# A change to a kernel

A Trainium2 kernel in Tile for eight cores. Each change is traced through the code before it is run; then its result is given, and at the end why.

## The inputs

From the reference program:

~~~python
kernel_name = 'mk_xattn_seq_d2_seqx_r8_cdd753'
~~~

The reference program's inputs, by name, type and shape, before any split over the cores:

~~~text
x: bfloat16 [8, 128, 256]
ctx_2048: bfloat16 [8, 128, 256]
L0_xattn_ln1_w: bfloat16 [256]
L0_xattn_ln1_b: bfloat16 [256]
L0_xattn_ln2_w: bfloat16 [256]
L0_xattn_ln2_b: bfloat16 [256]
L0_xattn_maa_x: bfloat16 [256]
L0_xattn_maa_w1: bfloat16 [256, 160]
L0_xattn_maa_w2: bfloat16 [5, 32, 256]
L0_xattn_maa_stack: bfloat16 [5, 256]
L0_xattn_time_decay: bfloat16 [256]
L0_xattn_decay_w1: bfloat16 [256, 64]
L0_xattn_decay_w2: bfloat16 [64, 256]
L0_xattn_faaaa: bfloat16 [32, 8]
L0_xattn_Wr: bfloat16 [256, 256]
L0_xattn_Wk: bfloat16 [256, 256]
L0_xattn_Wv: bfloat16 [256, 256]
L0_xattn_Wg: bfloat16 [256, 256]
L0_xattn_Wo: bfloat16 [256, 256]
L0_xattn_gn_w: bfloat16 [256]
L0_xattn_gn_b: bfloat16 [256]
L0_xattn_ffn_maa_k: bfloat16 [256]
L0_xattn_ffn_maa_r: bfloat16 [256]
L0_xattn_ffn_Wk: bfloat16 [256, 256]
L0_xattn_ffn_Wr: bfloat16 [256, 256]
L0_xattn_ffn_Wv: bfloat16 [256, 256]
L1_xattn_Wqkv0: bfloat16 [3072, 128]
L1_xattn_Wqkv1: bfloat16 [3072, 128]
L1_xattn_Winj0: bfloat16 [3072, 128]
L1_xattn_Winj1: bfloat16 [3072, 128]
L1_xattn_Wo: bfloat16 [128, 1024]
L1_xattn_bo: bfloat16 [128]
L1_xattn_r_w_bias: bfloat16 [16, 64]
~~~

## The kernel

This version passes the check below. Lines that stand in the diff are not repeated here, as marked.

~~~python
from concourse import mybir
import concourse.bass as bass
from concourse.masks import make_identity
AF = mybir.ActivationFunctionType
ALU = mybir.AluOpType
AX = mybir.AxisListType
BF = mybir.dt.bfloat16
FH = mybir.dt.float16
F32 = mybir.dt.float32
ET = mybir.EngineType
def input_shard_spec():
    c = ("core_a", "core_b", "hbm")
    return {"x": (c, None, None), "ctx_2048": (c, None, None)}
def kernel(tc, ins, outs):
    with tc.sbuf_pool(name="sb", bufs=1) as sb, tc.psum_pool(name="ps", bufs=1) as ps:
        with tc.manual_schedule(engines={ET.PE, ET.Activation, ET.DVE, ET.Pool, ET.SP}):
            _body(tc, ins, outs, sb, ps)
def _body(tc, ins, outs, sb, ps):
    nc = tc.nc
    ins = {k: v[tuple(slice(None) for _ in v.shape)] for k, v in ins.items()}
    P0 = "L0_xattn_"
    P1 = "L1_xattn_"
# ... lines 23 to 29 stand in the diff
    def mms(lst, start=True, stop=True):
        n = len(lst)
        for i, (o, l, r) in enumerate(lst):
            mm(o, l, r, start and i == 0, stop and i == n - 1)
    def v2(ap):
        return ap.rearrange("p (a t) -> p a t", a=2)
    xin = ins["x"][0]
    ctx = ins["ctx_2048"][0]
    def load_vec(eng, name, src, n):
        t = T([128, n], BF, name)
        with nc.allow_non_contiguous_dma(reason="small vector"):
            eng.dma_start(out=t[:], in_=src.rearrange("(a p) -> p a", p=128))
        return t
    def load_T(name, src):
        r, c = src.shape
# ... lines 45 to 51 stand in the diff
    SP.dma_start(out=x[:], in_=xin)
    mw1 = T([128, 2, 160], BF, "mw1")
# ... lines 54 to 80 stand in the diff
    WvT = load_T("WvT", ins[P0 + "Wv"])
# ... lines 82 to 87 stand in the diff
    tdec = load_vec(G, "tdec", ins[P0 + "time_decay"], 2)
    s0 = T([128, 2, 8], BF, "s0")
# ... lines 90 to 166 stand in the diff
    mms([(pw[:, 0:128], dw1[:, e, :], cur[e]) for e in range(2)], stop=False)
    def feat(pf, WT, src, start, stop):
        mms([(pf[:, o * 128:(o + 1) * 128], WT[:, e, o * 128:(o + 1) * 128], src[e]) for o in range(2) for e in range(2)], start, stop)
    xm = {}
    def pm_mm(f, b):
        pm = bank(b, f"pm{f}")
        l = []
        for e in range(2):
            o = pm[:, e * 128:(e + 1) * 128]
            if f < 4:
                l.append((o, w2A[:, f, e * 128:(e + 1) * 128], xA[:]))
            l.append((o, w2B[:, f, e * 128:(e + 1) * 128], xB[:]))
        mms(l)
        return pm
    def xm_tt(f, pm):
# ... lines 182 to 217 stand in the diff
        mms([(pv[:, d * 128:(d + 1) * 128], sel[:, dh * 4 + d, :], vT[:, Ti, :]) for d in range(4)])
        return pv
    pv0 = vexp(0, 0)
    pm3 = pm_mm(3, 2)
    prT = bank(7, "prT")
    feat(prT, WrT, cur, True, False)
    pv1 = vexp(1, 3)
    V.tensor_tensor(ae[0][:, 0:4, 1:128], pv0[:].rearrange("p (d t) -> p d t", d=4)[:, :, 0:127],
                    kT[:, 0:1, 0:127].to_broadcast([128, 4, 127]), ALU.mult)
    xm_tt(3, pm3)
    ve = {}
    def ve_copy(c, pv):
        ve[c] = T([128, 4, 128], BF, f"ve{c}")
        A.copy(ve[c][:], pv[:].rearrange("p (d t) -> p d t", d=4))
    def ae_tt(eng, c):
        Ti, dh = c // 2, c % 2
# ... lines 234 to 247 stand in the diff
    def scan(c):
        Ti, dh = c // 2, c % 2
        S[c] = T([128, 4, 128], BF, f"S{c}")
        V.tensor_tensor_scan(S[c][:].rearrange("p a b -> p (a b)"), wext[Ti][:].rearrange("p a b -> p (a b)"),
                             ae[Ti][:, dh * 4:dh * 4 + 4, :].rearrange("p a b -> p (a b)"), 0.0, ALU.mult, ALU.add)
# ... lines 253 to 336 stand in the diff
    rwf = T([128, 8], F32, "rwf")
# ... lines 338 to 392 stand in the diff
        l = []
        for w in range(2):
# ... lines 395 to 416 stand in the diff
    def qk_z(p):
        l = []
        for w in range(2):
# ... lines 420 to 436 stand in the diff
            for par in range(2):
                r0 = par * 64
                mm(s1b[p][par][:, it * 256:(it + 1) * 256], qT[p][r0:r0 + 64, it * 128:(it + 1) * 128], kT1[p][r0:r0 + 64, :], it == 0, it == 1)
    def maxes(p):
# ... lines 441 to 454 stand in the diff
                mm(s2b[p][par][:, jt * 256:(jt + 1) * 256], kT1[p][r0:r0 + 64, jt * 128:(jt + 1) * 128], qT[p][r0:r0 + 64, :], jt == 0)
        for par in range(2):
            r0 = par * 64
            mm(v2(s2b[p][par][:]), hot[r0:r0 + 64, :],
               mT[p][r0:r0 + 64].rearrange("p a b -> p (a b)")[:, None, :].to_broadcast([64, 2, 256]), stop=True)
    def exps(p):
        for par in range(2):
# ... lines 462 to 468 stand in the diff
            for it in range(2):
                o = (it * 2 + par) * 65
                for jt in range(2):
                    mm(po[p][:, o:o + 65], Pt[h][:, jt, it * 128:(it + 1) * 128], v1[:, jt, h, :], n == 0, n == 7)
                    n += 1
    def norm(p):
        ov = po[p][:, 0:260].rearrange("p (g d) -> p g d", d=65)
# ... lines 476 to 535 stand in the diff
            V.tensor_scalar(yh[:, it, :], py[:, it * 128:(it + 1) * 128], mv3[:, it, 0:1], rs3[:, it:it + 1], ALU.subtract, ALU.mult)
            PE.transpose(pyt[:, it, :], yh[:, it, :], idh[:])
        V.tensor_copy(mine[:].rearrange("p (a b) -> p a b", a=2), pyt[:])
        cc.remote_dma_broadcast_einops(every[:], mine[:], remote_sem=recv, repeat="R p f -> S p R f")
        cc.wait_inc(recv, 16, acquire=[every[:]])
    SP.dma_start(out=outs[0][:].rearrange("b p l -> p b l"), in_=every[:])
~~~

## The check

Each version is built for the chip and then run in the instruction-level simulator with its race detector on. The run must end, and the outputs must be finite and agree with the reference within bounds. A version can fail by a data race, a semaphore race, a deadlock, NaN or inf, wrong values, a read of memory that it has not written, or a refusal by the build. The simulator fills memory that was never written with NaN and refuses most reads of bytes that still belong to an earlier tile. Tile gives a tile its slot at its first write; tiles of one tag take their slots in the order in which the code first writes them, while other ready work may be reordered; a deadlock over slots is found when the kernel is built.

## Change 1, to the kernel above

~~~diff
--- before.py
+++ after.py
@@ -23,7 +23,8 @@
     V, A, G, PE, SP = nc.vector, nc.scalar, nc.gpsimd, nc.tensor, nc.sync
     def T(shape, dt, name):
         return sb.tile(shape, dt, name=name)
-    def bank(i, name, shape=(128, 512), dt=F32):
+    def bank(i, name, shape=None, dt=F32):
+        shape = shape or (128, 512)
         return ps.tile(list(shape), dt, name=name, tag=f"b{i}")
     def mm(o, l, r, start=False, stop=False):
         PE.matmul(o, l, r, start=start, stop=stop, skip_group_check=True)
@@ -45,7 +46,12 @@
         t = T([128, c // 128, r], BF, name)
         SP.dma_start_transpose(t[:], src)
         return t
-    A.preload_act_table(AF.Sqrt)
+    dmy = T([128, 512], BF, "dmy")
+    V.memset(dmy[:], 0.0)
+    def fill(t, n, cols=512):
+        for _ in range(n):
+            mm(t[:, 0:cols], dmy[:, 0:128], dmy[:, 0:cols], True, True)
+    A.preload_act_table(AF.Abs_reciprocal_sqrt)
     idf = T([128, 128], F32, "idf")
     make_identity(nc, idf[:])
     x = T([128, 256], BF, "x")
@@ -54,27 +60,37 @@
     A.dma_start(out=mw1[:], in_=ins[P0 + "maa_w1"].rearrange("(a p) c -> p a c", p=128))
     ln1w = load_vec(SP, "ln1w", ins[P0 + "ln1_w"], 2)
     ln1b = load_vec(A, "ln1b", ins[P0 + "ln1_b"], 2)
-    mx_x = load_vec(A, "mx_x", ins[P0 + "maa_x"], 2)
+    mx_x = load_vec(G, "mx_x", ins[P0 + "maa_x"], 2)
+    prev1 = load_vec(G, "prev1", ctx[1], 2)
     w2f = T([128, 256], BF, "w2f")
-    A.dma_start(out=w2f[:], in_=ins[P0 + "maa_w2"][0:4].flatten_outer_dims())
-    prev1 = load_vec(G, "prev1", ctx[1], 2)
+    G.dma_start(out=w2f[:], in_=ins[P0 + "maa_w2"][0:4].flatten_outer_dims())
     eps = T([128, 1], F32, "eps")
     V.memset(eps[:], 1e-5)
+    xB = T([128, 128], FH, "xB")
+    V.memset(xB[:], 0.0)
+    V.memset(xB[32:33, :], 1.0)
+    hsel = T([128, 16], BF, "hsel")
+    with nc.allow_low_precision(reason="exact 0/1"):
+        V.tensor_reduce(hsel[:], idf[:].rearrange("p (h d) -> p h d", d=8), AX.X, ALU.add)
+    blk = T([128, 128], BF, "blk")
+    V.tensor_copy(blk[:].rearrange("p (h d) -> p h d", d=8), hsel[:, :, None].to_broadcast([128, 16, 8]))
+    idb = T([128, 128], BF, "idb")
+    V.tensor_copy(idb[:], idf[:])
+    idh = T([128, 128], FH, "idh")
+    V.tensor_copy(idh[:], idf[:])
     w2B = T([128, 5, 256], BF, "w2B")
     V.memset(w2B[:], 0.0)
-    A.dma_start(out=w2B[0:32, 4, :], in_=ins[P0 + "maa_w2"][4])
-    A.dma_start(out=w2B[32:33, :, :], in_=ins[P0 + "maa_stack"].rearrange("(o f) e -> o f e", o=1))
+    msk = T([128, 4], F32, "msk")
+    V.tensor_reduce(msk[:], idf[:].rearrange("p (f c) -> p f c", f=4), AX.X, ALU.add)
+    R = T([128, 1032], BF, "R")
+    A.activation(R[:, 0:1024].rearrange("p (d m) -> p d m", d=8), blk[:, None, :].to_broadcast([128, 8, 128]), AF.Copy, scale=-0.125)
+    sel = T([128, 8, 128], BF, "sel")
+    A.activation(sel[:].rearrange("p d (h k) -> p d h k", k=8),
+                 idb[:].rearrange("p (h d) -> p d h", d=8)[:, :, :, None].to_broadcast([128, 8, 16, 8]), AF.Copy)
     dw1 = T([128, 2, 128], BF, "dw1")
     V.memset(dw1[:, :, 64:128], 0.0)
     dw2 = T([128, 256], BF, "dw2")
     V.memset(dw2[64:128, :], 0.0)
-    xB = T([128, 128], FH, "xB")
-    V.memset(xB[:], 0.0)
-    V.memset(xB[32:33, :], 1.0)
-    mB = T([128, 2, 256], FH, "mB")
-    mA = T([128, 2, 256], FH, "mA")
-    V.memset(mA[:, :, 160:256], 0.0)
-    V.memset(mB[:, :, 160:256], 0.0)
     wext = [T([128, 4, 128], F32, f"wext{i}") for i in range(2)]
     for i in range(2):
         V.memset(wext[i][:, :, 0:1], 0.0)
@@ -82,6 +98,8 @@
     WkT = load_T("WkT", ins[P0 + "Wk"])
     WrT = load_T("WrT", ins[P0 + "Wr"])
     WgT = load_T("WgT", ins[P0 + "Wg"])
+    G.dma_start(out=w2B[0:32, 4, :], in_=ins[P0 + "maa_w2"][4])
+    G.dma_start(out=w2B[32:33, :, :], in_=ins[P0 + "maa_stack"].rearrange("(o f) e -> o f e", o=1))
     with nc.allow_non_contiguous_dma(reason="small rows"):
         G.dma_start(out=dw1[:, :, 0:64], in_=ins[P0 + "decay_w1"].rearrange("(a p) c -> p a c", p=128))
     G.dma_start(out=dw2[0:64, :], in_=ins[P0 + "decay_w2"])
@@ -90,77 +108,61 @@
     with nc.allow_non_contiguous_dma(reason="state"):
         G.dma_start(out=s0[:], in_=ctx[2:10, :].flatten().rearrange("(T p d) -> p T d", p=128, d=8))
     uvec = load_vec(G, "uvec", ins[P0 + "faaaa"].flatten(), 2)
-    gnw = T([128, 256], BF, "gnw")
-    G.dma_start(out=gnw[:], in_=ins[P0 + "gn_w"].rearrange("(o f) -> o f", o=1).to_broadcast([128, 256]))
-    gnb = T([128, 256], BF, "gnb")
-    G.dma_start(out=gnb[:], in_=ins[P0 + "gn_b"].rearrange("(o f) -> o f", o=1).to_broadcast([128, 256]))
+    gnw = load_vec(G, "gnw", ins[P0 + "gn_w"], 2)
+    gnb = load_vec(G, "gnb", ins[P0 + "gn_b"], 2)
     WoT = load_T("WoT", ins[P0 + "Wo"])
     FkT = load_T("FkT", ins[P0 + "ffn_Wk"])
+    fmk = load_vec(SP, "fmk", ins[P0 + "ffn_maa_k"], 2)
     FrT = load_T("FrT", ins[P0 + "ffn_Wr"])
+    fmr = load_vec(SP, "fmr", ins[P0 + "ffn_maa_r"], 2)
+    u = T([128, 256], BF, "u")
+    SP.dma_start(out=u[:], in_=ctx)
     FvT = load_T("FvT", ins[P0 + "ffn_Wv"])
-    fmk = load_vec(SP, "fmk", ins[P0 + "ffn_maa_k"], 2)
-    fmr = load_vec(SP, "fmr", ins[P0 + "ffn_maa_r"], 2)
     ln2w = load_vec(SP, "ln2w", ins[P0 + "ln2_w"], 2)
     ln2b = load_vec(SP, "ln2b", ins[P0 + "ln2_b"], 2)
     prev0 = load_vec(SP, "prev0", ctx[0], 2)
-    u = T([128, 256], BF, "u")
-    SP.dma_start(out=u[:], in_=ctx)
     rwb = load_vec(SP, "rwb", ins[P1 + "r_w_bias"].flatten(), 8)
     bo = load_vec(SP, "bo", ins[P1 + "bo"], 1)
     Wi = [load_T(f"Wi{c}", ins[P1 + f"Winj{c}"]) for c in range(2)]
     Wq = [load_T(f"Wq{c}", ins[P1 + f"Wqkv{c}"]) for c in range(2)]
     W1oT = load_T("W1oT", ins[P1 + "Wo"])
-    idb = T([128, 128], BF, "idb")
-    V.tensor_copy(idb[:], idf[:])
-    idh = T([128, 128], FH, "idh")
-    V.tensor_copy(idh[:], idf[:])
-    msk = T([128, 4], F32, "msk")
-    V.tensor_reduce(msk[:], idf[:].rearrange("p (f c) -> p f c", f=4), AX.X, ALU.add)
-    hsel = T([128, 16], BF, "hsel")
-    with nc.allow_low_precision(reason="exact 0/1"):
-        V.tensor_reduce(hsel[:], idf[:].rearrange("p (h d) -> p h d", d=8), AX.X, ALU.add)
-    blk = T([128, 128], BF, "blk")
-    V.tensor_copy(blk[:].rearrange("p (h d) -> p h d", d=8), hsel[:, :, None].to_broadcast([128, 16, 8]))
+    pt = bank(0, "pt")
+    fill(pt, 7)
     st = T([128, 6], F32, "st")
     mv = T([128, 2], F32, "mv")
-    sd = T([128, 1], F32, "sd")
     rs = T([128, 1], F32, "rs")
+    V.tensor_scalar(R[:].rearrange("p (d r) -> p d r", r=129)[:, :, 0:128].rearrange("p d (h e) -> p d h e", e=8)[:, :, :, 0],
+                    hsel[:, None, :].to_broadcast([128, 8, 16]), 0.875, None, ALU.mult)
     V.bn_stats(st[:], x[:])
     V.bn_aggr(mv[:], st[:])
-    A.activation(sd[:], mv[:, 1:2], AF.Sqrt, bias=eps[:])
-    A.preload_act_table(AF.Exp)
-    lnw = T([128, 2], F32, "lnw")
-    V.tensor_copy(lnw[:], ln1w[:])
-    mxf = T([128, 2, 2], F32, "mxf")
-    V.tensor_copy(mxf[:, 0, :], mx_x[:])
-    V.tensor_scalar(mxf[:, 1, :], mx_x[:], -1.0, 1.0, ALU.mult, ALU.add)
-    V.reciprocal(rs[:], sd[:])
+    A.activation(rs[:], mv[:, 1:2], AF.Abs_reciprocal_sqrt, bias=eps[:])
+    bc = T([128, 128], BF, "bc")
+    V.scalar_tensor_tensor(bc[:], blk[:], -0.125, idb[:], ALU.mult, ALU.add)
     xh = T([128, 256], FH, "xh")
     V.tensor_scalar(xh[:], x[:], mv[:, 0:1], rs[:], ALU.subtract, ALU.mult)
+    mxf = T([128, 2], F32, "mxf")
+    V.tensor_copy(mxf[:], mx_x[:])
     xe = T([128, 2, 130], FH, "xe")
     V.tensor_copy(xe[:, :, 1], prev1[:])
-    w2A = T([128, 4, 256], BF, "w2A")
+    mB = T([128, 2, 160], FH, "mB")
     for e in range(2):
-        A.activation(mB[:, e, 0:160], mw1[:, e, :], AF.Copy, scale=mxf[:, 0, e:e + 1])
-    pt = bank(0, "pt")
+        A.activation(mB[:, e, :], mw1[:, e, :], AF.Copy, scale=mxf[:, e:e + 1])
+    A.preload_act_table(AF.Exp)
     mms([(pt[:, e * 128:(e + 1) * 128], xh[:, e * 128:(e + 1) * 128], idh[:]) for e in range(2)])
-    V.tensor_scalar(xe[:, 1, 2:130], pt[:, 128:256], ln1w[:, 1:2], ln1b[:, 1:2], ALU.mult, ALU.add)
-    A.activation(xe[:, 0, 2:130], pt[:, 0:128], AF.Identity, bias=ln1b[:, 0:1], scale=lnw[:, 0:1])
-    V.tensor_tensor(mA[:, :, 0:160], mw1[:], mB[:, :, 0:160], ALU.subtract)
+    for e in range(2):
+        V.tensor_scalar(xe[:, e, 2:130], pt[:, e * 128:(e + 1) * 128], ln1w[:, e:e + 1], ln1b[:, e:e + 1], ALU.mult, ALU.add)
     cur = [xe[:, e, 2:130] for e in range(2)]
-    prv = [xe[:, e, 1:129] for e in range(2)]
     sx = T([128, 2, 128], FH, "sx")
     V.tensor_tensor(sx[:], xe[:, :, 1:129], xe[:, :, 2:130], ALU.subtract)
     pl = bank(1, "pl")
-    l = []
-    for o in range(2):
-        for e in range(2):
-            l.append((pl[:, o * 128:(o + 1) * 128], mA[:, e, o * 128:(o + 1) * 128], cur[e]))
-            l.append((pl[:, o * 128:(o + 1) * 128], mB[:, e, o * 128:(o + 1) * 128], prv[e]))
-    mms(l)
+    fill(pl, 2, 256)
+    ln = [(pl[0:(128, 32)[o], o * 128:(o + 1) * 128], w_[:, e, o * 128:min(160, o * 128 + 128)], s_[e])
+          for w_, s_ in ((mw1, cur), (mB, [sx[:, 0, :], sx[:, 1, :]])) for o in range(2) for e in range(2)]
+    mms(ln)
     xA = T([128, 128], FH, "xA")
     A.activation(xA[:], pl[:, 0:128], AF.Tanh)
     A.activation(xB[0:32, :], pl[0:32, 128:256], AF.Tanh)
+    w2A = T([128, 4, 256], BF, "w2A")
     for f in (1, 2, 0, 3):
         V.tensor_scalar(w2A[:, f, :], w2f[:], msk[:, f:f + 1], None, ALU.mult)
     pw = bank(0, "pw")
@@ -182,36 +184,33 @@
         t = T([128, 2, 128], FH, f"xm{f}")
         V.tensor_tensor(t[:], v2(pm[:, 0:256]), sx[:], ALU.mult)
         xm[f] = [t[:, e, :] for e in range(2)]
+    pvT = bank(5, "pvT")
+    feat(pvT, WvT, cur, True, False)
     pm1 = pm_mm(1, 2)
     pm2 = pm_mm(2, 3)
-    pvT = bank(5, "pvT")
-    feat(pvT, WvT, cur, True, False)
+    pm0 = pm_mm(0, 4)
     xm_tt(1, pm1)
     xm_tt(2, pm2)
+    xm_tt(0, pm0)
+    ae = [T([128, 8, 128], BF, f"ae{i}") for i in range(2)]
+    for i in range(2):
+        V.tensor_copy(ae[i][:, :, 0], s0[:, i, :])
     mms([(pw[:, 0:128], dw1[:, e, :], xm[1][e]) for e in range(2)], start=False)
     dwT = T([128, 128], FH, "dwT")
     A.activation(dwT[:], pw[:, 0:128], AF.Tanh)
-    pm0 = pm_mm(0, 4)
     feat(pvT, WvT, xm[2], False, True)
     vT = T([128, 2, 128], FH, "vT")
     A.copy(vT[:], v2(pvT[:, 0:256]))
-    xm_tt(0, pm0)
     pw2 = bank(1, "pw2")
     mms([(pw2[:, i * 128:(i + 1) * 128], dw2[:, i * 128:(i + 1) * 128], dwT[:]) for i in range(2)])
     e1 = T([128, 2, 128], F32, "e1")
     A.activation(e1[:, 0, :], pw2[:, 0:128], AF.Exp, bias=tdec[:, 0:1])
-    sel = T([128, 8, 128], BF, "sel")
-    V.tensor_copy(sel[:].rearrange("p d (h k) -> p d h k", k=8),
-                  idb[:].rearrange("p (h d) -> p d h", d=8)[:, :, :, None].to_broadcast([128, 8, 16, 8]))
     pkT = bank(6, "pkT")
     feat(pkT, WkT, cur, True, False)
     feat(pkT, WkT, xm[0], False, True)
     A.activation(wext[0][:, :, 1:128], e1[:, 0:1, 0:127].to_broadcast([128, 4, 127]), AF.Exp, scale=-1.0)
     kT = T([128, 2, 128], FH, "kT")
     V.tensor_copy(kT[:], v2(pkT[:, 0:256]))
-    ae = [T([128, 8, 128], BF, f"ae{i}") for i in range(2)]
-    for i in range(2):
-        V.tensor_copy(ae[i][:, :, 0], s0[:, i, :])
     def vexp(c, b):
         Ti, dh = c // 2, c % 2
         pv = bank(b, f"pv{c}")
@@ -234,14 +233,14 @@
         eng.tensor_tensor(ae[Ti][:, dh * 4:dh * 4 + 4, 1:128], ve[c][:, :, 0:127],
                           kT[:, Ti:Ti + 1, 0:127].to_broadcast([128, 4, 127]), ALU.mult)
     ve_copy(1, pv1)
+    pm4 = pm_mm(4, 4)
     feat(prT, WrT, xm[3], False, True)
-    pm4 = pm_mm(4, 4)
+    pv2 = vexp(2, 5)
+    pv3 = vexp(3, 0)
     rT = T([128, 2, 128], BF, "rT")
     A.copy(rT[:], v2(prT[:, 0:256]))
-    pv2 = vexp(2, 5)
-    pv3 = vexp(3, 0)
+    ve_copy(2, pv2)
     A.activation(e1[:, 1, :], pw2[:, 128:256], AF.Exp, bias=tdec[:, 1:2])
-    ve_copy(2, pv2)
     A.activation(wext[1][:, :, 1:128], e1[:, 1:2, 0:127].to_broadcast([128, 4, 127]), AF.Exp, scale=-1.0)
     S = {}
     pr = {}
@@ -253,84 +252,93 @@
     def prod(c):
         pr[c] = T([128, 4, 128], BF, f"pr{c}")
         V.tensor_tensor(pr[c][:], S[c][:], rT[:, c // 2:c // 2 + 1, :].to_broadcast([128, 4, 128]), ALU.mult)
-    R = T([128, 1032], BF, "R")
-    patt = bank(6, "patt")
+    patt = [bank(6 + i, f"patt{i}") for i in range(2)]
     def red(c):
         Ti, dh = c // 2, c % 2
         for d in range(4):
             o = (dh * 4 + d) * 128
-            mm(patt[:, Ti * 128:(Ti + 1) * 128], pr[c][:, d, :], R[:, o:o + 128], start=(c == 0 and d == 0))
+            mm(patt[Ti][:, 0:128], pr[c][:, d, :], R[:, o:o + 128], start=False, stop=(dh == 1 and d == 3))
+    blkU = T([128, 2, 128], BF, "blkU")
+    for i in range(2):
+        G.tensor_scalar(blkU[:, i, :], blk[:], uvec[:, i:i + 1], None, ALU.mult)
+    lnw2 = T([128, 2], F32, "lnw2")
+    mxs = []
+    for p in range(8):
+        m = T([128, 2, 128], BF, f"mx{p}")
+        G.memset(m[:], 0.0)
+        mxs.append(m)
+    v1 = T([128, 2, 16, 65], FH, "v1")
+    G.memset(v1[:, :, :, 64:65], 1.0)
+    hot = T([128, 128], BF, "hot")
+    G.memset(hot[:], 0.0)
+    G.memset(hot[0:1, :], 1.0)
+    G.memset(hot[64:65, :], 1.0)
+    gnf = T([128, 2, 2], F32, "gnf")
+    G.tensor_scalar(gnf[:, 0, :], gnw[:], 0.5, None, ALU.mult)
+    G.tensor_scalar(gnf[:, 1, :], gnb[:], 0.5, None, ALU.mult)
     scan(0)
     ae_tt(V, 1)
     xm_tt(4, pm4)
-    V.tensor_scalar(R[:, 0:1024].rearrange("p (d m) -> p d m", d=8), blk[:, None, :].to_broadcast([128, 8, 128]), -0.125, None, ALU.mult)
-    V.tensor_scalar(R[:].rearrange("p (d r) -> p d r", r=129)[:, :, 0:128].rearrange("p d (h e) -> p d h e", e=8)[:, :, :, 0],
-                    hsel[:, None, :].to_broadcast([128, 8, 16]), 0.875, None, ALU.mult)
-    prod(0)
-    scan(1)
     pg = bank(2, "pg")
-    mms([(pg[:, 0:256], cur[e], WgT[:, e, :]) for e in range(2)] + [(pg[:, 0:256], xm[4][e], WgT[:, e, :]) for e in range(2)])
+    feat(pg, WgT, cur, True, False)
+    feat(pg, WgT, xm[4], False, True)
     ve_copy(3, pv3)
-    th = T([128, 256], F32, "th")
-    A.activation(th[:], pg[:, 0:256], AF.Tanh, scale=0.5)
-    yg = T([128, 256], F32, "yg")
-    A.copy(yg[:], pg[:, 0:256])
-    A.preload_act_table(AF.Sqrt)
-    red(0)
-    blkU = T([128, 2, 128], BF, "blkU")
-    for i in range(2):
-        G.tensor_scalar(blkU[:, i, :], blk[:], uvec[:, i:i + 1], None, ALU.mult)
-    bc = T([128, 128], BF, "bc")
-    V.scalar_tensor_tensor(bc[:], blk[:], -0.125, idb[:], ALU.mult, ALU.add)
     ae_tt(G, 2)
     rk = T([128, 2, 128], BF, "rk")
     G.tensor_tensor(rk[:], rT[:], kT[:], ALU.mult)
     ae_tt(G, 3)
-    pc = bank(7, "pc")
+    th = T([128, 256], F32, "th")
+    A.activation(th[:], pg[:, 0:256], AF.Tanh, scale=0.5)
+    A.preload_act_table(AF.Abs_reciprocal_sqrt)
+    prod(0)
+    scan(1)
+    pc = bank(3, "pc")
     mms([(pc[:, i * 128:(i + 1) * 128], blkU[:, i, :], rk[:, i, :]) for i in range(2)])
-    prod(1)
-    scan(2)
-    red(1)
     cx = T([128, 2, 128], FH, "cx")
     A.copy(cx[:], v2(pc[:, 0:256]))
     cv = T([128, 2, 128], BF, "cv")
     G.tensor_tensor(cv[:], cx[:], vT[:], ALU.mult)
-    g2 = T([128, 256], F32, "g2")
-    V.scalar_tensor_tensor(g2[:], th[:], 1.0, yg[:], ALU.add, ALU.mult)
+    pn = [bank((0, 5)[i], f"pn{i}") for i in range(2)]
+    g2T = T([128, 2, 128], FH, "g2T")
+    V.scalar_tensor_tensor(g2T[:].rearrange("p a b -> p (a b)"), th[:], 1.0, pg[:, 0:256], ALU.add, ALU.mult)
+    prod(1)
+    scan(2)
+    for i in range(2):
+        mm(patt[i][:, 0:128], cv[:, i, :], bc[:], start=True)
+    red(0)
+    red(1)
+    WoW = [T([128, 2, 256], FH, f"WoW{i}") for i in range(2)]
+    for i in range(2):
+        for e in range(2):
+            A.activation(WoW[i][:, e, :], WoT[:, e, :], AF.Copy, scale=gnf[:, i, e:e + 1])
+    px1 = bank(1, "px1")
+    mms([(px1[:, 0:256], idb[:], x[:])] + [(px1[:, 0:256], g2T[:, e, :], WoW[1][:, e, :]) for e in range(2)], stop=False)
     prod(2)
     scan(3)
+    sq = T([128, 2, 128], F32, "sq")
+    vs = T([128, 2, 16], F32, "vs")
+    rg = T([128, 2, 16], F32, "rg")
+    nrm = T([128, 2, 128], FH, "nrm")
+    agT = T([128, 2, 128], FH, "agT")
+    def gn_a(i):
+        A.activation(sq[:, i, :], patt[i][:, 0:128], AF.Square)
+        V.tensor_reduce(vs[:, i, :], sq[:, i, :].rearrange("p (h d) -> p h d", d=8), AX.X, ALU.add)
+        A.activation(rg[:, i, :], vs[:, i, :], AF.Abs_reciprocal_sqrt, bias=eps[:], scale=0.125)
+    def gn_b(i):
+        V.tensor_tensor(nrm[:, i, :].rearrange("p (h d) -> p h d", d=8), patt[i][:, 0:128].rearrange("p (h d) -> p h d", d=8),
+                        rg[:, i, :, None].to_broadcast([128, 16, 8]), ALU.mult)
+        mm(pn[i][:, 0:128], nrm[:, i, :], idh[:], True, True)
+    def gn_c(i):
+        V.tensor_tensor(agT[:, i, :], pn[i][:, 0:128], g2T[:, i, :], ALU.mult)
+        mm(px1[:, 0:256], agT[:, i, :], WoW[0][:, i, :], stop=(i == 1))
+    fill(pn[0], 3)
     red(2)
-    for i in range(2):
-        mm(patt[:, i * 128:(i + 1) * 128], cv[:, i, :], bc[:])
-    gw = T([128, 256], F32, "gw")
-    V.scalar_tensor_tensor(gw[:], g2[:], 0.5, gnw[:], ALU.mult, ALU.mult)
-    gb = T([128, 256], FH, "gb")
     prod(3)
-    red(3)
-    V.scalar_tensor_tensor(gb[:], g2[:], 0.5, gnb[:], ALU.mult, ALU.mult)
-    px1 = bank(1, "px1")
-    mm(px1[:, 0:256], idb[:], x[:], start=True)
-    pagt = bank(0, "pagt")
-    mms([(pagt[:, e * 128:(e + 1) * 128], gb[:, e * 128:(e + 1) * 128], idh[:]) for e in range(2)], stop=False)
-    sq = T([128, 256], F32, "sq")
-    A.activation(sq[:], patt[:, 0:256], AF.Square)
-    vs = T([128, 32], F32, "vs")
-    V.tensor_reduce(vs[:], sq[:].rearrange("p (h d) -> p h d", d=8), AX.X, ALU.add)
-    sdg = T([128, 32], F32, "sdg")
-    A.activation(sdg[:], vs[:], AF.Sqrt, bias=eps[:], scale=0.125)
-    ag0 = T([128, 256], F32, "ag0")
-    V.tensor_tensor(ag0[:], patt[:, 0:256], gw[:], ALU.mult)
-    rg = T([128, 32], F32, "rg")
-    V.reciprocal(rg[:], sdg[:])
-    ag = T([128, 256], FH, "ag")
-    V.tensor_tensor(ag[:].rearrange("p (h d) -> p h d", d=8), ag0[:].rearrange("p (h d) -> p h d", d=8),
-                    rg[:, :, None].to_broadcast([128, 32, 8]), ALU.mult)
-    mms([(pagt[:, e * 128:(e + 1) * 128], ag[:, e * 128:(e + 1) * 128], idh[:]) for e in range(2)], start=False)
-    agT = T([128, 2, 128], FH, "agT")
-    A.copy(agT[:, 0, :], pagt[:, 0:128])
-    V.tensor_copy(agT[:, 1, :], pagt[:, 128:256])
-    mms([(px1[:, 0:256], agT[:, e, :], WoT[:, e, :]) for e in range(2)], start=False)
-    lnw2 = T([128, 2], F32, "lnw2")
+    fk = [T([128, 2, 256], FH, f"fk{i}") for i in range(2)]
+    fr = [T([128, 2, 256], FH, f"fr{i}") for i in range(2)]
+    fmf = T([128, 2, 2], F32, "fmf")
+    G.tensor_copy(fmf[:, 0, :], fmk[:])
+    G.tensor_copy(fmf[:, 1, :], fmr[:])
     G.tensor_copy(lnw2[:], ln2w[:])
     xe2 = T([128, 2, 130], FH, "xe2")
     G.tensor_copy(xe2[:, :, 1], prev0[:])
@@ -338,55 +346,23 @@
     G.tensor_scalar(rwf[:], rwb[:], 0.125, None, ALU.mult)
     bof = T([128, 1], F32, "bof")
     G.tensor_copy(bof[:], bo[:])
-    fk = [T([128, 2, 256], FH, f"fk{i}") for i in range(2)]
-    fr = [T([128, 2, 256], FH, f"fr{i}") for i in range(2)]
-    for (AB, W_, m_) in ((fk, FkT, fmk), (fr, FrT, fmr)):
+    for j, (AB, W_) in enumerate(((fk, FkT), (fr, FrT))):
         for e in range(2):
-            G.tensor_scalar(AB[1][:, e, :], W_[:, e, :], m_[:, e:e + 1], None, ALU.mult)
+            A.activation(AB[1][:, e, :], W_[:, e, :], AF.Copy, scale=fmf[:, j, e:e + 1])
         G.tensor_tensor(AB[0][:], W_[:], AB[1][:], ALU.subtract)
-    mxs = []
-    for p in range(8):
-        m = T([128, 2, 128], BF, f"mx{p}")
-        G.memset(m[:], 0.0)
-        mxs.append(m)
-    v1 = T([128, 2, 16, 65], FH, "v1")
-    G.memset(v1[:, :, :, 64:65], 1.0)
+    A.activation(sq[:, 0, :], patt[0][:, 0:128], AF.Square)
+    red(3)
+    A.activation(sq[:, 1, :], patt[1][:, 0:128], AF.Square)
+    for i in range(2):
+        V.tensor_reduce(vs[:, i, :], sq[:, i, :].rearrange("p (h d) -> p h d", d=8), AX.X, ALU.add)
+        A.activation(rg[:, i, :], vs[:, i, :], AF.Abs_reciprocal_sqrt, bias=eps[:], scale=0.125)
+    fill(pn[0], 2)
+    gn_b(0)
+    gn_b(1)
+    gn_c(0)
+    gn_c(1)
     def uc(c):
         return u[:, c * 128:(c + 1) * 128]
-    st2 = T([128, 6], F32, "st2")
-    mv2 = T([128, 2], F32, "mv2")
-    sd2 = T([128, 1], F32, "sd2")
-    rs2 = T([128, 1], F32, "rs2")
-    V.bn_stats(st2[:], px1[:, 0:256])
-    V.bn_aggr(mv2[:], st2[:])
-    A.activation(sd2[:], mv2[:, 1:2], AF.Sqrt, bias=eps[:])
-    A.preload_act_table(AF.Exp)
-    V.reciprocal(rs2[:], sd2[:])
-    xh2 = T([128, 256], FH, "xh2")
-    V.tensor_scalar(xh2[:], px1[:, 0:256], mv2[:, 0:1], rs2[:], ALU.subtract, ALU.mult)
-    pt2 = bank(2, "pt2")
-    mms([(pt2[:, e * 128:(e + 1) * 128], xh2[:, e * 128:(e + 1) * 128], idh[:]) for e in range(2)])
-    V.tensor_scalar(xe2[:, 0, 2:130], pt2[:, 0:128], ln2w[:, 0:1], ln2b[:, 0:1], ALU.mult, ALU.add)
-    A.activation(xe2[:, 1, 2:130], pt2[:, 128:256], AF.Identity, bias=ln2b[:, 1:2], scale=lnw2[:, 1:2])
-    cur2 = [xe2[:, e, 2:130] for e in range(2)]
-    prv2 = [xe2[:, e, 1:129] for e in range(2)]
-    pk = bank(3, "pk")
-    l = []
-    for o in range(2):
-        for e in range(2):
-            l.append((pk[:, o * 128:(o + 1) * 128], fk[0][:, e, o * 128:(o + 1) * 128], cur2[e]))
-            l.append((pk[:, o * 128:(o + 1) * 128], fk[1][:, e, o * 128:(o + 1) * 128], prv2[e]))
-    mms(l)
-    prr = bank(5, "prr")
-    mms([(prr[:, 0:256], cur2[e], fr[0][:, e, :]) for e in range(2)] + [(prr[:, 0:256], prv2[e], fr[1][:, e, :]) for e in range(2)])
-    r1 = T([128, 2, 128], FH, "r1")
-    V.tensor_scalar(r1[:], v2(pk[:, 0:256]), 0.0, 0.7071067811865476, ALU.max, ALU.mult)
-    kk = T([128, 2, 128], FH, "kk")
-    V.tensor_tensor(kk[:], r1[:], r1[:], ALU.mult)
-    thr = T([128, 256], F32, "thr")
-    A.activation(thr[:], prr[:, 0:256], AF.Tanh, scale=0.5)
-    pkv = bank(4, "pkv")
-    mms([(pkv[:, 0:256], kk[:, e, :], FvT[:, e, :]) for e in range(2)])
     pj = {}
     def qk_u(p, b):
         pj[p] = bank(b, f"pq{p}")
@@ -395,22 +371,52 @@
             o0 = w * 1024 + p * 128
             l += [(pj[p][:, w * 256 + c * 128:w * 256 + (c + 1) * 128], Wi[c][:, 0, o0:o0 + 128], uc(c)) for c in range(2)]
         mms(l, stop=False)
+    st2 = T([128, 6], F32, "st2")
+    mv2 = T([128, 2], F32, "mv2")
+    rs2 = T([128, 1], F32, "rs2")
+    V.bn_stats(st2[:], px1[:, 0:256])
+    V.bn_aggr(mv2[:], st2[:])
+    A.activation(rs2[:], mv2[:, 1:2], AF.Abs_reciprocal_sqrt, bias=eps[:])
+    A.preload_act_table(AF.Exp)
+    xh2 = T([128, 256], FH, "xh2")
+    V.tensor_scalar(xh2[:], px1[:, 0:256], mv2[:, 0:1], rs2[:], ALU.subtract, ALU.mult)
+    pt2 = bank(2, "pt2")
+    fill(pt2, 4)
+    mms([(pt2[:, e * 128:(e + 1) * 128], xh2[:, e * 128:(e + 1) * 128], idh[:]) for e in range(2)])
+    V.tensor_scalar(xe2[:, 0, 2:130], pt2[:, 0:128], ln2w[:, 0:1], ln2b[:, 0:1], ALU.mult, ALU.add)
+    A.activation(xe2[:, 1, 2:130], pt2[:, 128:256], AF.Identity, bias=ln2b[:, 1:2], scale=lnw2[:, 1:2])
+    cur2 = [xe2[:, e, 2:130] for e in range(2)]
+    prv2 = [xe2[:, e, 1:129] for e in range(2)]
+    pk = bank(3, "pk")
+    l = []
+    for e in range(2):
+        for o in range(2):
+            l.append((pk[:, o * 128:(o + 1) * 128], fk[0][:, e, o * 128:(o + 1) * 128], cur2[e]))
+            l.append((pk[:, o * 128:(o + 1) * 128], fk[1][:, e, o * 128:(o + 1) * 128], prv2[e]))
+    mms(l)
+    prr = bank(5, "prr")
+    mms([(prr[:, 0:256], cur2[e], fr[0][:, e, :]) for e in range(2)] + [(prr[:, 0:256], prv2[e], fr[1][:, e, :]) for e in range(2)])
+    kk = T([128, 2, 128], FH, "kk")
+    r1 = T([128, 2, 128], FH, "r1")
+    V.tensor_scalar(r1[:], v2(pk[:, 0:256]), 0.0, None, ALU.max)
+    V.tensor_tensor(kk[:], r1[:], r1[:], ALU.mult)
+    thr = T([128, 256], F32, "thr")
+    A.activation(thr[:], prr[:, 0:256], AF.Tanh, scale=0.5)
+    pkv = bank(4, "pkv")
+    mms([(pkv[:, 0:256], kk[:, e, :], FvT[:, e, :]) for e in range(2)])
     qk_u(0, 6)
     qk_u(1, 7)
     tmp = T([128, 256], F32, "tmp")
     V.scalar_tensor_tensor(tmp[:], thr[:], 1.0, pkv[:, 0:256], ALU.add, ALU.mult)
     z = T([128, 256], FH, "z")
-    V.tensor_tensor(z[:], tmp[:], px1[:, 0:256], ALU.add)
+    V.scalar_tensor_tensor(z[:], tmp[:], 0.5, px1[:, 0:256], ALU.mult, ALU.add)
     zb = T([128, 256], FH, "zb")
     G.tensor_scalar(zb[:], z[:], bof[:], None, ALU.add)
     every = T([128, 8, 256], BF, "every")
     mine = T([128, 256], BF, "mine")
-    hot = T([128, 128], BF, "hot")
-    G.memset(hot[:], 0.0)
-    G.memset(hot[0:1, :], 1.0)
-    G.memset(hot[64:65, :], 1.0)
     def zc(c):
         return z[:, c * 128:(c + 1) * 128]
+    b4 = bank(4, "po_tm")
     qT, kT1 = {}, {}
     attn = T([128, 8, 2, 128], FH, "attn")
     attT = T([128, 8, 256], FH, "attT")
@@ -420,17 +426,20 @@
             o0 = w * 1024 + p * 128
             l += [(pj[p][:, w * 256 + c * 128:w * 256 + (c + 1) * 128], Wq[c][:, 0, o0:o0 + 128], zc(c)) for c in range(2)]
         mms(l, start=False)
-    def qk_evac(p):
+    def q_evac(p):
         qT[p] = T([128, 256], FH, f"q{p}")
         A.activation(qT[p][:], pj[p][:, 0:256], AF.Identity, bias=rwf[:, p:p + 1], scale=0.125)
+    def k_evac(p):
         kT1[p] = T([128, 256], FH, f"k{p}")
         V.tensor_copy(kT1[p][:], pj[p][:, 256:512])
-    def v_proj(hf, c, b):
-        pvv = bank(b, f"pvv{hf}{c}")
+    pvv = {}
+    def v_mm(hf, c):
+        pvv[hf, c] = bank(7, f"pvv{hf}{c}")
         o0 = 2048 + hf * 512
-        mms([(pvv[:], uc(c), Wi[c][:, 0, o0:o0 + 512]), (pvv[:], zc(c), Wq[c][:, 0, o0:o0 + 512])])
-        A.copy(v1[:, c, hf * 8:(hf + 1) * 8, 0:64], pvv[:].rearrange("p (h d) -> p h d", d=64))
-    s1b, s2b, po, mT, Pt = {}, {}, {}, {}, {}
+        mms([(pvv[hf, c][:], uc(c), Wi[c][:, 0, o0:o0 + 512]), (pvv[hf, c][:], zc(c), Wq[c][:, 0, o0:o0 + 512])])
+    def v_evac(hf, c):
+        A.copy(v1[:, c, hf * 8:(hf + 1) * 8, 0:64], pvv[hf, c][:].rearrange("p (h d) -> p h d", d=64))
+    s1b, s2b, po, mT, Pt, pmx, ptt = {}, {}, {}, {}, {}, {}, {}
     def s1(p):
         s1b[p] = [bank((2 * p + par) % 3, f"s1_{p}_{par}") for par in range(2)]
         for it in range(2):
@@ -441,14 +450,15 @@
         with nc.allow_low_precision(reason="max rounded to bf16"):
             for par in range(2):
                 V.tensor_reduce(mxs[p][:, :, 64 * par], s1b[p][par][:].rearrange("p (i j) -> p i j", i=2), AX.X, ALU.max, negate=True)
-    def tm(p, b):
-        pm = bank(b, f"pmx{p}", (128, 2, 128), BF)
+    def tm(p):
+        pmx[p] = b4[:, 384:512].bitcast(BF).rearrange("p (a b) -> p a b", a=2)
         for it in range(2):
-            PE.transpose(pm[:, it, :], mxs[p][:, it, :], idb[:])
+            PE.transpose(pmx[p][:, it, :], mxs[p][:, it, :], idb[:])
+    def tm_evac(eng, p):
         mT[p] = T([128, 2, 128], BF, f"mT{p}")
-        V.tensor_copy(mT[p][:], pm[:])
+        (A.copy if eng is A else V.tensor_copy)(mT[p][:], pmx[p])
     def s2(p):
-        s2b[p] = [bank(3 + par, f"s2_{p}_{par}") for par in range(2)]
+        s2b[p] = [bank((3, 5)[par], f"s2_{p}_{par}") for par in range(2)]
         for jt in range(2):
             for par in range(2):
                 r0 = par * 64
@@ -462,7 +472,7 @@
             Pt[2 * p + par] = T([128, 2, 256], BF, f"P{2 * p + par}")
             A.activation(Pt[2 * p + par][:], v2(s2b[p][par][:]), AF.Exp)
     def pv(p):
-        po[p] = bank(5, f"po{p}")
+        po[p] = b4[:, 0:260]
         n = 0
         for par in range(2):
             h = 2 * p + par
@@ -476,60 +486,71 @@
         rc = T([128, 4], F32, f"rc{p}")
         V.reciprocal(rc[:], ov[:, :, 64])
         V.tensor_tensor(attn[:, p].rearrange("p i (h d) -> p (i h) d", d=64), ov[:, :, 0:64], rc[:, :, None].to_broadcast([128, 4, 64]), ALU.mult)
-    def ptr(p, b):
-        pp = bank(b, f"ptr{p}", (128, 2, 128), FH)
+    def ptr(p):
+        ptt[p] = bank(7, f"ptr{p}", (128, 2, 128), FH)
         for it in range(2):
-            PE.transpose(pp[:, it, :], attn[:, p, it, :], idh[:])
-        A.copy(v2(attT[:, p, :]), pp[:])
+            PE.transpose(ptt[p][:, it, :], attn[:, p, it, :], idh[:])
+    def ptr_evac(p):
+        A.copy(v2(attT[:, p, :]), ptt[p][:])
     def collective_ctx():
         return tc.collective(replica_groups=[list(range(8))], shared_outs=[every[:]], sems=1)
     with collective_ctx() as cc:
         (recv,) = cc.sems
         qk_z(0)
-        qk_evac(0)
+        q_evac(0)
+        k_evac(0)
         qk_z(1)
-        qk_evac(1)
-        vu = [(0, 0), (0, 1), (1, 0), (1, 1)]
-        for s in range(1, 11):
-            if s - 1 < 8:
-                s1(s - 1)
-                maxes(s - 1)
+        q_evac(1)
+        k_evac(1)
+        py = None
+        for s in range(0, 11):
+            if s < 8:
+                s1(s)
+                maxes(s)
+            if 0 <= s - 1 < 8:
+                s2(s - 1)
+                exps(s - 1)
+            if s + 2 < 8:
+                qk_u(s + 2, 6)
+                qk_z(s + 2)
+            if s < 4:
+                v_mm(s // 2, s % 2)
+            if 0 <= s - 3 < 8:
+                ptr(s - 3)
             if 0 <= s - 2 < 8:
-                s2(s - 2)
-                exps(s - 2)
-            if s + 1 < 8:
-                qk_u(s + 1, 6)
-                qk_z(s + 1)
-                qk_evac(s + 1)
-            if s <= 2:
-                v_proj(0, s - 1, 7)
-            elif s <= 4 + 1 and s >= 4:
-                v_proj(1, s - 4, 7)
+                pv(s - 2)
+            if s < 8:
+                tm(s)
+                tm_evac(A, s)
+            if s < 4:
+                v_evac(s // 2, s % 2)
             if 0 <= s - 3 < 8:
-                pv(s - 3)
-            if s - 1 < 8:
-                tm(s - 1, 7)
-            if 0 <= s - 3 < 8:
-                norm(s - 3)
-                ptr(s - 3, 6)
-            if s == 9:
-                A.preload_act_table(AF.Sqrt)
-        py = bank(0, "py")
-        l = [(py[:, it * 128:(it + 1) * 128], zb[:, it * 128:(it + 1) * 128], idh[:]) for it in range(2)]
-        for n in range(8):
-            for it in range(2):
-                l.append((py[:, it * 128:(it + 1) * 128], attT[:, n, it * 128:(it + 1) * 128], W1oT[:, n, :]))
-        mms(l)
+                ptr_evac(s - 3)
+            if s + 2 < 8:
+                k_evac(s + 2)
+                q_evac(s + 2)
+            if 0 <= s - 2 < 8:
+                norm(s - 2)
+            if s == 8:
+                A.preload_act_table(AF.Abs_reciprocal_sqrt)
+            if s == 6:
+                py = bank(6, "py")
+                mms([(py[:, it * 128:(it + 1) * 128], zb[:, it * 128:(it + 1) * 128], idh[:]) for it in range(2)], stop=False)
+                for n in range(3):
+                    for it in range(2):
+                        mm(py[:, it * 128:(it + 1) * 128], attT[:, n, it * 128:(it + 1) * 128], W1oT[:, n, :])
+            if s >= 6:
+                n = s - 3
+                for it in range(2):
+                    mm(py[:, it * 128:(it + 1) * 128], attT[:, n, it * 128:(it + 1) * 128], W1oT[:, n, :], stop=(n == 7))
         st3 = T([128, 2, 6], F32, "st3")
         mv3 = T([128, 2, 2], F32, "mv3")
-        sd3 = T([128, 2], F32, "sd3")
         rs3 = T([128, 2], F32, "rs3")
         for it in range(2):
             V.bn_stats(st3[:, it, :], py[:, it * 128:(it + 1) * 128])
         for it in range(2):
             V.bn_aggr(mv3[:, it, :], st3[:, it, :])
-        A.activation(sd3[:], mv3[:, :, 1], AF.Sqrt, bias=eps[:])
-        V.reciprocal(rs3[:], sd3[:])
+        A.activation(rs3[:], mv3[:, :, 1], AF.Abs_reciprocal_sqrt, bias=eps[:])
         yh = T([128, 2, 128], FH, "yh")
         pyt = bank(1, "pyt", (128, 2, 128), FH)
         for it in range(2):
~~~

### Trace

1. Hunks in order.
   - `bank` default shape becomes `None`. `dmy`/`fill` are added, and Sqrt tables become `AF.Abs_reciprocal_sqrt`.
   - Loads move between queues. `xB`, `hsel`, `blk`, `idb`, `idh`, `msk`, `R` and `sel` are built earlier.
   - `gnw`/`gnb` become [128,2] vectors. `mA` is dropped, `mB` shrinks to [128,2,160], and `pl` is rebuilt from `mw1`·cur + `mB`·sx.
   - `pm0` moves ahead of the `xm_tt` calls; `pm4`, `pv2`, `pv3` are reordered.
   - `patt` splits over tags b6 and b7, `pc` goes to b3, `pn` to b0 and b5, and the gate is transposed (`g2T`, `WoW`).
   - The FFN factor 0.5 moves into `z`; `qk_u` moves.
   - Attention: `b4` is one tile on tag b4 for `po` and `pmx`; `pvv` and `ptr` both use tag b7; `s2` uses b3 and b5; evacuations are separated from their matmuls; the loop is `range(0, 11)`; `py` sits on b6.

2. `fill(pt, 7)` writes 512 columns from the zeroed `dmy` with start and stop. Could it spoil `pt`? The next `mms` has start on its first item; that clears the bits of the whole bank, so the second half overwrites. The same holds for `pl`: the first item of `ln` writes all 128 partitions with start, so the 32-row block at columns 128:256 finds clear bits and overwrites.

3. Algebra of `pl`: formerly (mw1−mB)·cur + mB·prv. With `sx` = prv − cur this equals mw1·cur + mB·sx. Slices are 0:128 and 128:160, matching outputs of 128 and 32 partitions, and `xB[0:32]` reads exactly `pl[0:32, 128:256]`. Values agree.

4. Early constants: `idf` comes from `make_identity` before `hsel` reads it; `hsel` precedes `blk`; `idb` precedes `sel`. `R[:, 0:1024]` is written by ACT, and the 0.875 diagonal is written later in the code by `V.tensor_scalar(R...`; Tile orders that overlap. `w2B` is memset before its two G loads. No read precedes its writer.

5. Early tags.
   - b0: pt, pw, pv0, pv3, pn0. `pw` is last read for `dwT`, before `vexp(0, 0)`; pv3 is read by `ve_copy(3, pv3)` before `fill(pn[0], 3)`.
   - b2: pm1, pm3, pg; pm3 is read by `xm_tt(3, pm3)` before pg.
   - b3: pm2, pv1, pc; pv1 is drained by `ve_copy(1, pv1)`.
   - b4: pm0, pm4, with `xm_tt(0, pm0)` between.
   - b5: pvT, pv2, pn1; `ve_copy(2, pv2)` precedes.
   - b6 and b7: pkT to patt0 and prT to patt1, after the `kT` and `rT` copies.

   Each release comes before the next writer without needing work queued behind it.

6. `patt`: is anything accumulated before a start? `red` now passes start=False, but `mm(patt[i][:, 0:128], cv[:, i, :], bc[:], start=True)` precedes `red(0)`. Each i owns a bank, so neither start clears the other's bits.

7. Gate: `feat(pg, WgT, ...)` gives [feature, token]; `g2T` is (tanh+1)·pg in that layout. `WoW[0]` and `WoW[1]` scale WoT's input-feature partitions by 0.5·gnw and 0.5·gnb. `pn` is `nrm` transposed, and `agT` multiplies one PSUM operand by one SBUF operand. The Trainium skill allows one PSUM tensor input for a VectorE instruction, and no added Pool operation touches PSUM. The sum equals the old formula.

8. FFN: relu² without the 1/√2 doubles `kk`, and `z` applies 0.5 to `tmp`. Same result.

9. `b4`: `po` covers columns 0:260 and `pmx` covers words 384:512, i.e. 256 bf16 per partition. Transposes clear the bank's bits, but `pv(p)` finishes its eight products before the later `tm`, and its n==0 product carries start. Data columns are disjoint.

10. Tag b6 in the loop: pj0 is drained by `q_evac(0)`/`k_evac(0)` before s=0's `qk_u(2, 6)`. At s=0 the pj2 evacuations close the trip, and at s=5 pj7 is evacuated before `py` at s=6. Here each next writer follows the evacuations.

11. Tag b7, bufs=1, is a single slot. s=0: pj1 was evacuated before the loop; `v_mm(0, 0)` fills pvv00 and `v_evac(0, 0)` empties it the same trip. s=1 and s=2 go alike with pvv01 and pvv10; `s - 3` is negative, so `ptr` does not run.

12. Trip s=3 is the only one where both `s < 4` and `0 <= s - 3` hold. Code order on PE: s1(3), s2(2), qk_u(5), qk_z(5), then `v_mm(1, 1)` writing pvv11 in b7, then `ptr(0)` whose `bank(7, f"ptr{p}", ...)` is another tile of tag b7, then `pv(1)`, then `tm(3)`. Can `ptr(0)` get the slot? It needs pvv11 released, and pvv11's reader is `v_evac(1, 1)`, an `A.copy`.

13. ACT order in the same trip: `exps(2)`, then `tm_evac(A, 3)`, then `v_evac(1, 1)`, then `ptr_evac(0)`. `tm_evac(A, 3)` copies `pmx[3]`, which the PE transposes of `tm(3)` write. So:
    - `ptr(0)` on PE waits for `v_evac(1, 1)` on ACT;
    - `v_evac(1, 1)` stands behind `tm_evac(A, 3)` on ACT;
    - `tm_evac(A, 3)` waits for `tm(3)` on PE;
    - `tm(3)` stands behind `ptr(0)` on PE.

    That is a closed ring.

14. Could the scheduler move `tm(3)` or `v_evac` forward? The body is wrapped in `tc.manual_schedule(engines={ET.PE, ET.Activation, ...})`, naming both engines, so their written order is taken as fixed. The Trainium skill says matmuls start and complete in program order and ScalarE is strict FIFO, so hardware gives no escape. Nor could `ptr(0)` be written before pvv11: first writes of one tag follow code order. The old loop did not meet this: `v_proj` did its matmuls and its `A.copy` together, before the next b7 user `tm`.

15. Remaining places. For s≥4 only `ptr` uses b7, each evacuated in its own trip. The last trip, s=10, does `ptr(7)`, its evacuation and the n=7 product with stop. `s2` on b3 and b5 is freed by `exps` each trip. Nothing else blocks. That the build accepts `Abs_reciprocal_sqrt` is not stated for certain; the Trainium skill warns about `Rsqrt` only.

16. Weighing: values, operand rules and the other tags close. The ring over tag b7 at s=3 does not depend on timing, since every edge is a queue order or a data/slot dependency. The expected failure is a deadlock over slots, found at build before any value is computed.

Verdict before the run: it deadlocks (chance of passing: 4 in 100).

### Result

The version deadlocked.

~~~text
concourse.bass_interp.DeadlockException: Deadlock detected!
Tile ptr0_755 (needed by I-756, InstMatmult from kernel.py::492) is waiting for a slot of tag 'b7' of pool 'ps' (bufs=1); all of that tag's slots are held by pvv11_752.
If the tiles on a line above must be live at the same time, raise bufs= for their tag or give some of them another tag.
Core 0, ins I-757, InstMatmult from kernel.py::492 deadlocked waiting for instruction I-756, InstMatmult from kernel.py::492 to start in instruction I-757
Core 0, ins I-758, InstMatmult from kernel.py::30 deadlocked waiting for instruction I-757, InstMatmult from kernel.py::492 to start in instruction I-758
Core 0, ins I-759, InstMatmult from kernel.py::30 deadlocked waiting for instruction I-758, InstMatmult from kernel.py::30 to start in instruction I-759
Core 0, ins I-760, InstMatmult from kernel.py::30 deadlocked waiting for instruction I-759, InstMatmult from kernel.py::30 to start in instruction I-760
Core 0, ins I-763, InstMatmult from kernel.py::30 deadlocked waiting for instruction I-761, InstMatmult from kernel.py::
~~~

## Trying a fix

Steps 12 to 14 already found this fault. The message's `ptr0_755` is the tile of `ptr(0)`, whose transpose I-756 is from line 492, and `pvv11_752` is the tile of `v_mm(1, 1)`. I-757 and the line-30 matmuls queue behind it; the message is cut afterwards. A repair must place `tm(3)` before `ptr(0)` on PE.

~~~diff
--- before.py
+++ after.py
@@ -516,6 +516,4 @@
             if s < 4:
                 v_mm(s // 2, s % 2)
-            if 0 <= s - 3 < 8:
-                ptr(s - 3)
             if 0 <= s - 2 < 8:
                 pv(s - 2)
@@ -526,4 +524,5 @@
                 v_evac(s // 2, s % 2)
             if 0 <= s - 3 < 8:
+                ptr(s - 3)
                 ptr_evac(s - 3)
             if s + 2 < 8:
~~~

On PE `tm(3)` now precedes `ptr(0)`, so `tm_evac(A, 3)` and then `v_evac(1, 1)` can finish and free b7 before the transposes need it. `attn` for `ptr` was written one trip earlier, and `py` still follows `ptr_evac`. No tile or byte is added. The remaining risk is a fault the build stop hid, such as the shared bank of `po` and `pmx`, the new activation function's accuracy, or a left-out line. Chance of passing: 80 in 100.

The patched version passed the check.

The pass confirms that the ring is gone and that nothing else in the check hid behind it; the patched version was not run on a chip. The patch cures the fault and leaves `v_evac` and `tm_evac` where the change put them; `ptr` and `ptr_evac` stand together again. It gives up `ptr` ahead of `pv` and `tm` on PE, also in trips s≥4, where no `pvv` tile is written. The try says "must place `tm(3)` before `ptr(0)`"; `v_evac` ahead of `tm_evac` on ACT would open the ring too (not run).

## Why change 1 failed

The rule that decides the case: in a one-slot tag the next tile's first write waits for the last reader of the tile before it, and that reader must not stand, on its own in-order engine, behind work that the waiting writer holds back. It comes from the slot rule and the written order of each engine. In the original kernel `v_proj` did its matmuls and its `A.copy` together, ahead of the next user of b7, `tm`.

On a chip. The build stops while the instructions are being ordered, so no program exists and nothing reaches a chip.

The trace in hindsight. The forecast was right. Steps 12 and 13 decided it, and they hold. The warning that step 15 cites is not about `Rsqrt` only, since it names `Reciprocal` as well; nothing in the forecast rested on it. Step 14 rested on an inference, that `tc.manual_schedule` keeps the written order; the printed chain from I-756 to I-760 agrees with it for PE, and the ACT order is not printed in the message. Step 15 left open whether `Abs_reciprocal_sqrt` is accepted; the patched version keeps those lines and passes, so that doubt closes for the check. Step 5 listed no tiles of tag b1; the patched version leaves that tag's lines unchanged.

To carry over. When a change parts a tile's fill from its evacuation and lets two tiles share a one-slot tag, list each engine's order from the first tile's fill to the second tile's evacuation, across trips too, and check that the first tile's evacuation does not stand behind work that depends on the second tile's fill or is queued behind it.
